# A change to a kernel

A Trainium2 kernel in raw Bass. Each change is traced through the code before it is run; then its result is given, and at the end why.

## The inputs

From the reference program:

~~~python
kernel_name = 'mk_macaron_d2_jaxref_r8_4ce686'
~~~

The reference program's inputs, by name, type and shape:

~~~text
L0_attn_x: float32 [16, 512, 128]
L0_attn_Wq_down: float32 [128, 1024]
L0_attn_Wk_down: float32 [128, 1024]
L0_attn_Wv_down: float32 [128, 1024]
L0_attn_Wq_up_c: float32 [64, 4]
L0_attn_Wq_up_e: float32 [64, 4]
L0_attn_Wk_up_c: float32 [64, 4]
L0_attn_Wk_up_e: float32 [64, 4]
L0_attn_Wv_up: float32 [64, 8]
L0_attn_Wc: float32 [128, 128]
L0_ffn_gamma_light: float32 [128]
L0_ffn_wq_light: float32 [128, 512]
L0_ffn_wkv_light: float32 [128, 1024]
L0_ffn_wo_light: float32 [512, 128]
L0_ffn_q_routing_token: float32 [128]
L0_ffn_kv_routing_token: float32 [128]
L0_ffn_gamma_heavy: float32 [128]
L0_ffn_wq_heavy: float32 [128, 512]
L0_ffn_wkv_heavy: float32 [1024, 128]
L0_ffn_wo_heavy: float32 [512, 128]
L1_attn_in_proj_weight: float32 [384, 128]
L1_attn_in_proj_bias: float32 [384]
L1_attn_logit_scale: float32 [16, 1, 1]
L1_attn_head_scale: float32 [16, 1, 1]
L1_attn_out_w: float32 [128, 128]
L1_attn_out_b: float32 [128]
L1_ffn_router_weight: float32 [64, 128]
L1_ffn_expert_bias: float32 [64]
L1_ffn_w1: float32 [64, 128, 64]
L1_ffn_w2: float32 [64, 64, 128]
L1_ffn_sw1: float32 [256, 128]
L1_ffn_sw2: float32 [128, 256]
~~~

## The kernel

This version passes the check below. Parts that the changes do not touch are left out, as marked.

~~~python
from contextlib import ExitStack
import numpy as np
import concourse.bass as bass
from concourse import mybir
F32 = mybir.dt.float32
BF16 = mybir.dt.bfloat16
I32 = mybir.dt.int32
U32 = mybir.dt.uint32
ALU = mybir.AluOpType
ACT = mybir.ActivationFunctionType
X_AX = mybir.AxisListType.X
P = 128
B, T, C = 16, 512, 128
TOK = B * T
NT = TOK // P
TPB = T // P
LN_EPS = 1e-5
HEADS, DH = 8, 64
PAIRS = HEADS // 2
HID = HEADS * DH
NQ, NKV = 128, 256
ITERS = 50
FETCH = 9.0 / 8.0
ROWS = 48
# ... lines 25 to 43 left out
def past(i, n):
    return not isinstance(i, int) or i >= n
# ... lines 46 to 52 left out
def router_prologue(nc, tag, x, scale_a, shift_b, s_rows, smax, na, logk, lw, w, ident, source=None, extra=()):
    PARTS = 4
    NPART = NT // PARTS
    with ExitStack() as ctx:
        A = Arena(nc, ctx, tag)
        rtok = A.sb("rtok", [P, 2])
        spot = A.sb("spot", [P, 2 * KV0 + ROWS])
        spots = [A.sb(f"spot{k}", [P, 2 * KV0 + ROWS], BF16) for k in range(3)]
# ... lines 61 to 63 left out
        wraw = A.sb("wraw", [P, 3, HID])
# ... lines 65 to 76 left out
        rwide = A.sb("rwide", [P, TPB, ROWS])
        dots = A.sb("dots", [ROWS, T])
        ps_t = [A.ps(f"ps_t{u}", [P, T]) for u in range(2)]
        ps_d = A.ps("ps_d", [ROWS, T])
        ps_m = A.ps("ps_m", [P, 2])
        ps_r = A.ps("ps_r", [ROWS, T])
        S = {n: A.sem(n) for n in ("rtok_in", "ident_in", "w_in", "filled", "mean_ps", "rcen_ready", "r_step", "spot_ready", "xT_ps", "xh_sb", "xl_sb", "d_ps",
                                   "dots_sb", "step", "var_ready", "std_ready", "nrm_ready", "rstd_ready", "wide_ready",
                                   "r_ps", "rows_ready")}
# ... lines 86 to 89 left out
        def _(sp):
# ... lines 91 to 93 left out
            if source is not None:
# ... lines 95 to 99 left out
            sp.dma_start(lw["wo"][:], w["wo_light"].rearrange("(p r) c -> r p c", r=P)).then_inc(S["w_in"], 16)
# ... lines 101 to 123 left out
        def _(pe):
# ... lines 125 to 129 left out
            def turn(b):
                if source is not None and b % (B // PARTS) == 0:
# ... lines 132 to 137 left out
            def dot(b):
# ... lines 139 to 142 left out
                for k in range(3):
                    nc.tensor.matmul(ps_d[:], spots[k][:, c0:c0 + ROWS], xh[b % 2][:], start=b == 0 and k == 0, stop=False)
                pe.wait_ge(S["xl_sb"], b + 1)
                nc.tensor.matmul(ps_d[:], spot[:, c0:c0 + ROWS], xl[b % 2][:], start=False, stop=b == B - 1).then_inc(S["d_ps"], 1)
# ... lines 147 to 172 left out
        def _(dve):
# ... lines 174 to 179 left out
            for b in range(B + 1):
                if b < B:
                    if source is not None and b % (B // PARTS) == 0:
# ... lines 183 to 215 left out
def router_end(nc, tag, scale_a, shift_b, s_rows, smax, na, logk, ident, st, dots):
    with ExitStack() as ctx:
# ... lines 218 to 226 left out
        wide = A.sb("wide", [P, TPB, ROWS])
        ps_r = A.ps("ps_r", [ROWS, T])
# ... lines 229 to 247 left out
        @block.vector
        def _(dve):
            ch = Chain(dve, step)
            col = lambda n: st[:, :, n:n + 1].rearrange("p n o -> p (n o)")
            ch.step(nc.vector.tensor_tensor(diff[:], col(1), col(4), ALU.subtract))
            nc.vector.tensor_tensor(ssq[:], col(2), col(5), ALU.add)
            ch.step(nc.vector.tensor_tensor(diff[:], diff[:], diff[:], ALU.mult))
            nc.vector.scalar_tensor_tensor(ssq[:], diff[:], C / 4.0, ssq[:], ALU.mult, ALU.add).then_inc(ssq_ready, 1)
            dve.wait_ge(ssq_ready, 1)
            nc.vector.tensor_scalar(var[:], ssq[:], 1.0 / C, LN_EPS, ALU.mult, ALU.add).then_inc(var_ready, 1)
            nc.vector.tensor_tensor(total[:], col(1), col(4), ALU.add)
            nc.vector.tensor_scalar(na[:], logk[:], -1.0, float(np.log(T)), ALU.mult, ALU.add)
            dve.wait_ge(std_ready, 1)
            nc.vector.reciprocal(rstd[:], std[:]).then_inc(rstd_ready, 1)
            dve.wait_ge(rstd_ready, 1)
            dve.wait_ge(filled, 1)
            by_batch = lambda t: t.rearrange("p (b j) -> p j b", j=TPB)
            nc.vector.tensor_tensor(wide[:, :, 0:B], by_batch(dots[:, 0]), by_batch(rstd[:]), ALU.mult)
            nc.vector.tensor_tensor(wide[:, :, KV0:KV0 + B], by_batch(dots[:, 1]), by_batch(rstd[:]), ALU.mult).then_inc(wide_ready, 1)
            dve.wait_ge(nrm_ready, 1)
            ch.step(nc.vector.tensor_tensor(t1[:], nrm[:], rstd[:], ALU.mult))
            ch.step(nc.vector.tensor_scalar(t1[:], t1[:], NORM_EPS, None, ALU.max))
            ch.step(nc.vector.reciprocal(t1[:], t1[:]))
            ch.step(nc.vector.scalar_tensor_tensor(scale_a[:], t1[:], float(C) ** 0.5, rstd[:], ALU.mult, ALU.mult))
            nc.vector.scalar_tensor_tensor(shift_b[:], total[:], -0.5, scale_a[:], ALU.mult, ALU.mult)
            dve.wait_ge(r_ps, 1)
            nc.vector.tensor_copy(s_rows[:], ps_r[:]).then_inc(rows_ready, 1)
            nc.vector.tensor_reduce(smax[:], ps_r[:], X_AX, ALU.max)
EXPERT_CONSTANTS = 13
def load_expert_constants(eng, w, c, sem):
    eng.dma_start(c["rT"][:], w["rT"]).then_inc(sem, 16)
    eng.dma_start(c["bias"][:], w["bias"].rearrange("(a b e) -> a b e", a=1, b=1).broadcast_to([P, 1, E])).then_inc(sem, 16)
    eng.dma_start(c["sw1T"][:], w["sw1T"]).then_inc(sem, 16)
    eng.dma_start(c["sw2T"][:], w["sw2T"].rearrange("(a r) c -> r a c", r=P)).then_inc(sem, 16)
    eng.dma_start(c["order"][:], w["order_tiles"]).then_inc(sem, 16)
    eng.dma_start(c["wbits"][:], w["bits_tiles"]).then_inc(sem, 16)
    eng.dma_start(c["pow2"][:], w["pow2"]).then_inc(sem, 16)
    eng.dma_start(c["back"][:], w["back"]).then_inc(sem, 16)
    eng.dma_start(c["mod8"][:], w["mod8"]).then_inc(sem, 16)
    eng.dma_start(c["div8"][:], w["div8"]).then_inc(sem, 16)
    eng.dma_start(c["own"][:], w["own"]).then_inc(sem, 16)
    eng.dma_start(c["later"][:], w["later"]).then_inc(sem, 16)
    eng.dma_start(c["spare"][:], w["spare"].rearrange("p (a j) -> p a j", a=1)).then_inc(sem, 16)
def light_attention(nc, tag, x, y, scale_a, shift_b, s_rows, smax, na, logk, route, lw, hw, w, ident, weff=None, consts=None):
    SM = DH ** -0.5
    VB = 4
    XR = 3
    wqkv, wo = lw["wqkv"], lw["wo"]
    with ExitStack() as ctx:
        A = Arena(nc, ctx, tag)
        xr = [A.sb(f"xr{n}", [P, C]) for n in range(XR)]
        xrT = A.sb("xrT", [P, P])
        qkT = A.sb("qkT", [P, 2, PAIRS, P])
        v = [A.sb(f"v{n}", [P, HEADS, DH]) for n in range(VB)]
        mx = A.sb("mx", [P, HEADS])
        ssub = A.sb("ssub", [P, HEADS, P])
        prob = [A.sb(f"prob{n}", [P, HEADS, P]) for n in range(2)]
        probT = A.sb("probT", [P, HEADS, P])
        rsum = A.sb("rsum", [P, HEADS])
        rec = [A.sb(f"rec{n}", [P, HEADS]) for n in range(2)]
        oT = A.sb("oT", [P, PAIRS, P])
        tmin = A.sb("tmin", [ROWS, T])
        eexp = A.sb("eexp", [ROWS, T])
        nm = A.sb("nm", [ROWS, 1])
        esum = A.sb("esum", [ROWS, 1])
        lsum = A.sb("lsum", [ROWS, 1])
        work = A.sb("work", [ROWS, T])
        vals = A.sb("vals", [ROWS, NKV // 8, 8])
        places = A.sb("places", [ROWS, NKV // 8, 8], U32)
        place = A.sb("place", [ROWS, NKV])
        one_minus = A.sb("one_minus", [ROWS, NKV])
        weight = A.sb("weight", [ROWS, NKV])
        hraw = A.sb("hraw", [P, 3 * HID])
        hgamma = A.sb("hgamma", [P, 1])
        if weff is not None:
            wdT = A.sb("wdT", [P, 3, AH // 2, C])
            wup = A.sb("wup", [P, 3, AD])
            up2 = A.sb("up2", [P, 3, 2, AD])
        ps_qk = A.ps("ps_qk", [P, 2, PAIRS, P])
        ps_v = A.ps("ps_v", [P, 512])
# ... lines 328 to 334 stand in the diff
            A.sem(n) for n in ("xrT_ps", "qk_ps", "v_ps", "s_ps", "pT_ps", "o_ps", "f_ps"))
        xrT_sb, qk_sb, v_sb, p_sb, pT_sb, oT_sb = (A.sem(n) for n in ("xrT_sb", "qk_sb", "v_sb", "p_sb", "pT_sb", "oT_sb"))
        nm_ready, tmin_ready, esum_ready, lsum_ready, na_ready = (
            A.sem(n) for n in ("nm_ready", "tmin_ready", "esum_ready", "lsum_ready", "na_ready"))
        u_ready, work_ready, top_ready = (A.sem(n) for n in ("u_ready", "work_ready", "top_ready"))
        place_ready, less_ready, weight_ready, rows_ps, rows_sb, hw_in = (
            A.sem(n) for n in ("place_ready", "less_ready", "weight_ready", "rows_ps", "rows_sb", "hw_in"))
        xr_stored, y_stored = [A.sem(f"xr_stored{n}") for n in range(XR)], A.sem("y_stored")
        const_in, la_in, up_ready, weff_ps = (A.sem(n) for n in ("const_in", "la_in", "up_ready", "weff_ps"))
        turned_clear, weff_sb = A.sem("turned_clear"), A.sem("weff_sb")
        block = ctx.enter_context(nc.Block())
        D0 = 3
        D1 = D0 + ITERS // 2
        RKV = NKV // 8
        E0 = D1 + RKV
        def windows(eng, body, between):
            for i in range(-1, NT + 3):
                descent = max(0, 2 * (i - D0) - 1) if D0 <= i < D1 else None
                body(i, i % VB, descent, i - D1 if D1 <= i < E0 else None)
                if i == E0 - 1:
                    between()
        def live(i, lag=0):
            return not isinstance(i, int) or 0 <= i - lag < NT
        def late(i, r):
            return r is not None or isinstance(i, int) and i >= D1
        def at(i, n):
# ... lines 361 to 381 stand in the diff
                    sp.dma_start(route["rows"][j // TPB].rearrange(TILES, p=P)[:, j % TPB], xr[j % XR][:]).then_inc(xr_stored[j % XR], 16)
                if j >= 5:
# ... lines 384 to 389 stand in the diff
            if consts is not None:
                sp.wait_ge(const_in, 16 * EXPERT_CONSTANTS)
            sp.wait_ge(hw_in, 64)
        @block.gpsimd
        def _(pool):
            if weff is not None:
                nc.gpsimd.memset(weff[:, 3:5], 0.0).then_inc(turned_clear, 1)
            def body(i, u, d, r):
                if live(i, 1):
                    pool.wait_ge(rec_ready, i)
                    pr, rc = prob[(u - 1) % 2], rec[(u - 1) % 2]
                    for n in range(2):
                        g = slice(PAIRS * n, PAIRS * n + PAIRS)
                        nc.gpsimd.tensor_tensor(pr[:, g], pr[:, g],
                                                rc[:, g].rearrange("p (h o) -> p h o", o=1).broadcast_to([P, PAIRS, P]),
                                                ALU.mult).then_inc(norm_ready, 1)
                if at(i, E0 + 1):
                    pool.wait_ge(work_ready, RKV + 1)
                    found = vals[:].rearrange("r n e -> r (n e)")
# ... lines 409 to 415 stand in the diff
                    for b in range(2):
                        gather_rows(nc, route, b)
            def between():
                pool.wait_ge(hw_in, 64)
                kv = hraw[:, HID:3 * HID].rearrange("p (h s d) -> p s h d", h=HEADS, s=2)
                nc.gpsimd.tensor_scalar(hw["wq"][:], hraw[:, 0:HID], hgamma[:, 0:1], None, ALU.mult)
                nc.gpsimd.tensor_scalar(hw["wk"][:].rearrange("p (h d) -> p h d", h=HEADS), kv[:, 0], hgamma[:, 0:1], None, ALU.mult)
                nc.gpsimd.tensor_scalar(hw["wv"][:].rearrange("p (h d) -> p h d", h=HEADS), kv[:, 1], hgamma[:, 0:1], None, ALU.mult)
            windows(pool, body, between)
        @block.tensor
        def _(pe):
            def body(i, u, d, r):
                if live(i):
                    pe.wait_ge(xrT_sb, i + 1)
                    if past(i, 1):
                        pe.wait_ge(qk_sb, i)
                    for t in range(2):
                        for p in range(PAIRS):
                            last = nc.tensor.matmul(ps_qk[:, t, p], wqkv[:, t, p * P:(p + 1) * P], xrT[:], start=True, stop=True)
                    last.then_inc(qk_ps, 1)
                if live(i, 3):
                    pe.wait_ge(oT_sb, i - 2)
                    if past(i, 4):
                        pe.wait_ge(y_ready, i - 3)
                    for p in range(PAIRS):
                        last = nc.tensor.matmul(ps_a[:, 2], oT[:, p], wo[:, p], start=p == 0, stop=p == PAIRS - 1)
                    last.then_inc(f_ps, 1)
                if live(i, 2):
                    if past(i, 3):
                        pe.wait_ge(pT_sb, 2 * i - 4)
                    for n in range(2):
                        pe.wait_ge(norm_ready, 2 * i - 3 + n)
                        for p in range(PAIRS):
                            last = nc.tensor.transpose(ps_t[:, n, p], prob[(u - 2) % 2][:, PAIRS * n + p], ident[:])
                        last.then_inc(pT_ps, 1)
                if live(i):
                    if past(i, 3):
                        pe.wait_ge(oT_sb, i - 2)
                    nc.tensor.matmul(ps_v[:], xrT[:], wqkv[:, 2, :], start=True, stop=True).then_inc(v_ps, 1)
                if live(i, -1):
                    pe.wait_ge(xr_ready, i + 2)
                    if past(i, 3):
                        pe.wait_ge(y_ready, i - 2)
                    nc.tensor.transpose(ps_a[:, 0], xr[(i + 1) % XR][:], ident[:]).then_inc(xrT_ps, 1)
                if live(i):
                    pe.wait_ge(qk_sb, i + 1)
                    if past(i, 1):
                        pe.wait_ge(sub_ready, i)
                    for p in range(PAIRS):
                        for s in range(2):
# ... lines 466 to 473 stand in the diff
                        for j in range(2):
                            last = nc.tensor.transpose(ps_rows[:, k, j], rows[:, j * P:(j + 1) * P], ident[0:ROWS, 0:ROWS])
                    last.then_inc(rows_ps, 1)
                if at(i, NT + 1) and weff is not None:
                    pe.wait_ge(la_in, 16 * 13)
                    pe.wait_ge(up_ready, 2)
                    pe.wait_ge(sub_ready, NT)
                    for n in range(3):
                        for p in range(AH // 2):
                            last = nc.tensor.matmul(ps_s[:, 0, n, 2 * AD * p:2 * AD * p + 2 * AD], wdT[:, n, p, :],
                                                    up2[:, n].rearrange("p s d -> p (s d)"), start=True, stop=True)
                    last.then_inc(weff_ps, 1)
                if live(i, 2):
                    pe.wait_ge(pT_sb, 2 * i - 2)
                    if live(i):
                        pe.wait_ge(v_sb, i + 1)
                    for p in range(PAIRS):
                        for s in range(2):
                            last = nc.tensor.matmul(ps_v[DH * s:DH * s + DH, p * P:(p + 1) * P], v[(u - 2) % VB][:, 2 * p + s],
                                                    probT[:, PAIRS * s + p], start=True, stop=True)
                    last.then_inc(o_ps, 1)
            windows(pe, body, lambda: None)
        @block.scalar
        def _(act):
            nc.scalar.preload_act_table_set("natural_log_exp_and_others")
            def make_xr(j):
                if past(j, XR):
                    act.wait_ge(xr_stored[j % XR], 16 * (j // XR))
                nc.scalar.activation(xr[j % XR][:], x[:, bass.ds(j, 1), :].rearrange("p o c -> p (o c)"), ACT.Identity,
                                     bias=shift_b[:, bass.ds(j, 1)], scale=scale_a[:, bass.ds(j, 1)]).then_inc(xr_ready, 1)
            def log_sum(d):
                act.wait_ge(tmin_ready, d + 1)
                nc.scalar.activation(eexp[:], tmin[:], ACT.Exp, bias=nm[:], accum_out=esum[:]).then_inc(esum_ready, 1)
                act.wait_ge(esum_ready, d + 1)
                nc.scalar.activation(lsum[:], esum[:], ACT.Ln).then_inc(lsum_ready, 1)
            def body(i, u, d, r):
                if live(i, 3):
                    act.wait_ge(o_ps, i - 2)
                    if past(i, 4):
                        act.wait_ge(f_ps, i - 3)
                    nc.scalar.copy(oT[:], ps_v[:].rearrange("p (a b) -> p a b", a=PAIRS)).then_inc(oT_sb, 1)
                if live(i, 1):
                    act.wait_ge(sub_ready, i)
# ... lines 517 to 529 stand in the diff
                        nc.scalar.copy(probT[:, PAIRS * n:PAIRS * n + PAIRS], ps_t[:, n]).then_inc(pT_sb, 1)
                if live(i):
                    act.wait_ge(v_ps, i + 1)
                    nc.scalar.copy(v[u][:], ps_v[:].rearrange("p (h d) -> p h d", h=HEADS)).then_inc(v_sb, 1)
                if live(i, -1):
                    act.wait_ge(xrT_ps, i + 2)
                    nc.scalar.copy(xrT[:], ps_a[:, 0]).then_inc(xrT_sb, 1)
                if live(i, -2) and late(i, r):
                    make_xr(i + 2)
                if d is not None and past(d, 1):
                    log_sum(d + 1)
                if at(i, D1):
                    act.wait_ge(u_ready, 1)
                    nc.scalar.activation(work[:], tmin[:], ACT.Exp).then_inc(work_ready, 1)
                if at(i, NT + 2) and weff is not None:
                    act.wait_ge(weff_ps, 1)
                    nc.scalar.copy(weff[:, 0:3], ps_s[:, 0, 0:3]).then_inc(weff_sb, 1)
            windows(act, body, lambda: None)
        @block.vector
        def _(dve):
            def make_xr(j):
                if past(j, XR):
                    dve.wait_ge(xr_stored[j % XR], 16 * (j // XR))
                nc.vector.scalar_tensor_tensor(xr[j % XR][:], x[:, bass.ds(j, 1), :].rearrange("p o c -> p (o c)"), scale_a[:, bass.ds(j, 1)],
                                               shift_b[:, bass.ds(j, 1)].broadcast_to([P, C]), ALU.mult, ALU.add).then_inc(xr_ready, 1)
            make_xr(0)
            def descend(d):
                if past(d, 1):
                    dve.wait_ge(na_ready, d)
                    nc.vector.nop(nofuse=True)
                nc.vector.tensor_scalar(nm[:], smax[:], na[:], -1.0, ALU.min, ALU.mult)
                nc.vector.tensor_scalar(tmin[:], s_rows[:], na[:], None, ALU.min).then_inc(tmin_ready, 1)
            def settle(d):
                dve.wait_ge(lsum_ready, d + 1)
                nc.vector.nop(nofuse=True)
                nc.vector.tensor_scalar(na[:], lsum[:], nm[:], logk[:], ALU.subtract, ALU.subtract).then_inc(na_ready, 1)
            def largest(r):
                dve.wait_ge(work_ready, r + 1)
                nc.vector.nop(nofuse=True)
                nc.vector.max(vals[:, r], work[:]).then_inc(top_ready, 1)
            def body(i, u, d, r):
                if live(i, 1):
                    dve.wait_ge(s_ps, i)
                    sc = ps_s[:].rearrange("p s a b -> p (s a) b")
                    nc.vector.tensor_reduce(mx[:], sc, X_AX, ALU.max).then_inc(mx_ready, 1)
                    dve.wait_ge(mx_ready, i)
                    if past(i, 2):
                        dve.wait_ge(p_sb, i - 1)
                    nc.vector.tensor_tensor(ssub[:], sc, mx[:].rearrange("p (h o) -> p h o", o=1).broadcast_to([P, HEADS, P]),
                                            ALU.subtract).then_inc(sub_ready, 1)
                if d is not None:
# ... lines 581 to 586 stand in the diff
                    dve.wait_ge(f_ps, i - 2)
                    j = i - 3
                    nc.vector.scalar_tensor_tensor(
                        y[:, bass.ds(j, 1), :].rearrange("p o c -> p (o c)"), ps_a[:, 2], 0.5,
                        x[:, bass.ds(j, 1), :].rearrange("p o c -> p (o c)"), ALU.mult, ALU.add).then_inc(y_ready, 1)
# ... lines 592 to 607 stand in the diff
                    nc.vector.tensor_scalar(tmin[:], s_rows[:], na[:], 0.0, ALU.subtract, ALU.min).then_inc(u_ready, 1)
                if r is not None:
                    if not past(r, 1):
                        largest(r)
                    dve.wait_ge(top_ready, r + 1)
                    nc.vector.nop(nofuse=True)
                    nc.vector.max_index(places[:, r], vals[:, r], work[:])
                    nc.vector.match_replace(work[:], vals[:, r], work[:], -1.0).then_inc(work_ready, 1)
                if at(i, E0 + 2) and weff is not None:
                    dve.wait_ge(la_in, 16 * 13)
                    nc.vector.memset(up2[:], 0.0).then_inc(up_ready, 1)
                    dve.wait_ge(up_ready, 1)
                    for s in range(2):
                        rows = slice(64 * s, 64 * s + 64)
                        last = nc.vector.tensor_copy(up2[rows, :, s], wup[rows])
                    last.then_inc(up_ready, 1)
                if at(i, NT + 2) and weff is not None:
                    dve.wait_ge(weff_sb, 1)
                    dve.wait_ge(turned_clear, 1)
                    for t in range(2):
                        straight, turned = (weff[:, k].rearrange("p (h d) -> p h d", h=AH) for k in (t, 3 + t))
                        for d in range(4, AD, 2):
                            nc.vector.tensor_scalar(turned[:, :, d:d + 1], straight[:, :, d + 1:d + 2], -1.0, None, ALU.mult)
                            nc.vector.tensor_copy(turned[:, :, d + 1:d + 2], straight[:, :, d:d + 1])
# ... lines 632 to 638 stand in the diff
            windows(dve, body, lambda: None)
def gather_rows(nc, route, b):
    for c, column in ((0, b), (1, KV0 + b), (2, KV0 + b)):
        nc.gpsimd.indirect_dma_start(out=route["xs"][b % 2][:, c, :], out_offset=None, in_=route["rows"][b][:, :],
                                     in_offset=bass.IndirectOffsetOnAxis(ap=route["index"][:, max(0, c - 1), column:column + 1], axis=0))\
            .then_inc(route["gathered"][b % 2], 16)
def heavy_attention(nc, tag, y, route, hw, ident, stats):
    SM = DH ** -0.5
    NS = NQ + NKV
    PH = PAIRS // 2
    with ExitStack() as ctx:
        A = Arena(nc, ctx, tag)
        wq, wk, wv, wo = hw["wq"], hw["wk"], hw["wv"], hw["wo"]
        xs, gathered, index, weight = route["xs"], route["gathered"], route["index"], route["weight"]
        xsT = A.sb("xsT", [P, NS])
        qT = A.sb("qT", [P, PAIRS, P])
        kT = A.sb("kT", [P, PAIRS, NKV])
        v = A.sb("v", [P, 2, HEADS, DH])
        mx = A.sb("mx", [P, 2, 2, PH])
        nmx = A.sb("nmx", [P, 2, 2, PH])
        prob = A.sb("prob", [P, 2, 2, PH, NKV])
        rsum = A.sb("rsum", [P, 2, 2, PH])
        rec = A.sb("rec", [P, 2, 2, PH])
        probT = A.sb("probT", [P, 2, 2, PH, 2, P])
        oT = A.sb("oT", [P, PAIRS, P])
        routed = [A.sb(f"routed{u}", [P, C]) for u in range(2)]
        ps_s = [A.ps(f"ps_s{n}", [P, 2, PH, NKV]) for n in range(2)]
        ps4 = A.ps("ps4", [P, 512])
        ps5 = A.ps("ps5", [P, 512])
        ps67 = A.ps("ps67", [P, 2, 512])
        S = {n: A.sem(n) for n in (
            "xs_ps", "q_ps", "k_ps", "v_ps", "s_ps", "pT_ps", "o_ps", "f_ps",
            "xs_sb", "q_sb", "k_sb", "v_sb", "p_sb", "pT_even", "pT_odd", "oT_sb", "f_sb",
            "mx_ready", "nmx_ready", "rec_ready", "norm_ready")}
        scattered = [A.sem(f"scattered{u}") for u in range(2)]
        y_in = [A.sem(f"y_in{u}") for u in range(2)]
        block = ctx.enter_context(nc.Block())
        def live(i, lag=0):
            return 0 <= i - lag < B
        @block.sync
        def _(sp):
            for b in range(B):
                sp.wait_ge(scattered[b % 2], 16 * (b // 2 + 1))
                sp.dma_start(y[:, TPB * b:TPB * b + TPB], route["out"][b].rearrange(TILES, p=P)).then_inc(y_in[b % 2], 16)
        @block.gpsimd
        def _(pool):
            for b in range(B):
                if b + 2 < B:
                    pool.wait_ge(S["xs_ps"], b + 1)
                    gather_rows(nc, route, b + 2)
                pool.wait_ge(S["f_sb"], b + 1)
                nc.gpsimd.indirect_dma_start(out=route["out"][b][:, :], out_offset=bass.IndirectOffsetOnAxis(ap=index[:, 0, b:b + 1], axis=0),
                                             in_=routed[b % 2][:, :], in_offset=None, compute_op=ALU.add,
                                             bounds_check=T - 1, oob_is_err=True).then_inc(scattered[b % 2], 16)
        @block.tensor
        def _(pe):
            def prob_turn(i, n):
                pe.wait_ge(S["norm_ready"], 2 * i + 1 + n)
                for s in range(2):
                    for p in range(PH):
                        for c in range(2):
                            last = nc.tensor.transpose(ps_s[n][:, s, p, c * P:(c + 1) * P], prob[:, n, s, p, c * P:(c + 1) * P],
                                                       ident[:])
                last.then_inc(S["pT_ps"], 1)
            for i in range(-1, B + 1):
                if live(i):
                    pe.wait_ge(S["q_sb"], i + 1)
                    pe.wait_ge(S["k_sb"], i + 1)
                    for n in range(2):
                        if i >= 1:
                            pe.wait_ge(S["pT_even"], 2 * i - 1 + n)
                            pe.wait_ge(S["pT_odd"], 2 * i - 1 + n)
                        for p in range(PH):
                            for s in range(2):
                                rows = slice(DH * s, DH * s + DH)
                                last = nc.tensor.matmul(ps_s[n][:, s, p], qT[rows, PH * n + p], kT[rows, PH * n + p],
                                                        start=True, stop=True)
                        last.then_inc(S["s_ps"], 1)
                if live(i, 1):
                    pe.wait_ge(S["oT_sb"], i)
                    if live(i):
                        pe.wait_ge(S["v_sb"], 2 * i + 2)
                    for p in range(PAIRS):
                        last = nc.tensor.matmul(ps5[:, 0:C], oT[:, p], wo[:, p], start=p == 0, stop=p == PAIRS - 1)
# ... lines 723 to 745 left out
                if live(i, -1):
                    for c, bank in enumerate((ps4, ps5)):
# ... lines 748 to 767 left out
        def _(act):
# ... lines 769 to 777 left out
            for i in range(-1, B + 1):
# ... lines 779 to 783 left out
                if live(i):
                    for c, bank in enumerate((ps4, ps5)):
                        act.wait_ge(S["v_ps"], 2 * i + 1 + c)
                        nc.scalar.activation(v[:, c], bank[:].rearrange("p (h d) -> p h d", h=HEADS), ACT.Copy,
                                             scale=weight[:, c, KV0 + i:KV0 + i + 1]).then_inc(S["v_sb"], 1)
# ... lines 789 to 804 left out
        def _(dve):
# ... lines 806 to 823 left out
            for i in range(0, B + 2):
# ... lines 825 to 827 left out
                if live(i, 1):
# ... lines 829 to 832 left out
                    nc.vector.tensor_scalar(routed[b % 2][:], ps5[:, 0:C], weight[:, 0, b:b + 1], 0.5, ALU.mult, ALU.mult)\
# ... lines 834 to 879 left out
AH, AL, AD = 16, 64, 8
# ... lines 881 to 890 left out
def stacked_attention(nc, tag, latent, y, scale_a, shift_b, w, image, ident, identb, stats, dots=None, joined=None, source=None):
# ... lines 892 to 897 left out
    with ExitStack() as ctx:
# ... lines 899 to 919 left out
        weff = joined if latent else A.sb("weff", [P, 5, C])
# ... lines 921 to 942 left out
        ps_a = A.ps("ps_a", [P, 512])
        ps_b = A.ps("ps_b", [P, 512])
        ps_c = A.ps("ps_c", [P, 512])
        ps_ab = ps_a[:].bitcast(BF16)
        S = {n: A.sem(n) for n in (
            "w_in", "zeroed", "weff_ready", "setup",
            "xn_step", "xn_ready", "xnT_ps", "xnT_sb", "q_ps", "rope_t", "roped", "r1_step",
            "part_ready", "store_done", "load0", "load1", "s1_ps", "s1_used", "s2_ps", "p_sb", "masked", "pv_ps", "o_sb", "otr_ps",
            "rec_ready", "yt_ready", "yT_ps", "yT_sb", "out_ps", "out_done", "v_ps", "v_sb", "m_step", "m_ready", "straight_ps", "shifted",
            "mT_ps", "mT_sb", "mrow0", "mrow1", "rtok_in", "rows_in", "n_step", "var_ready", "log_ready", "scale_ready", "shift_ready", "r_step", "rcen_ready", "dot_step", "qb_ready", "sum_ps", "floored", "ln_ready", "ls_ready")}
        load = (S["load0"], S["load1"])
        mrow = (S["mrow0"], S["mrow1"])
        def load_weights(sp):
# ... lines 956 to 961 left out
            else:
                sp.dma_start(weff[:, 0:3], w["winT"].rearrange("c (n m) -> c n m", n=3)).then_inc(S["w_in"], 16)
# ... lines 964 to 1025 left out
        def live(i, lag=0):
            return not isinstance(i, int) or 0 <= i - lag < B
        @block.sync
        def _(sp):
# ... lines 1030 to 1060 left out
            def load_half(i, u, g):
                if past(i, 0):
                    sp.wait_ge(S["s2_ps"], UB * i + UB // 2 * (g + 1))
                for t, stack in enumerate((qs[u], ks[u])):
# ... lines 1065 to 1078 left out
        def _(pool):
# ... lines 1080 to 1136 left out
            def route_dots(b, part):
# ... lines 1138 to 1150 left out
                for k, half in ((1, 64), (2, 32)) if part == 1 else ((3, 16), (4, 8), (5, 4), (6, 2), (7, 1)):
                    pool.wait_ge(S["dot_step"], n + k)
                    nc.gpsimd.nop(nofuse=True)
                    low, high = rows[:, :, 0:half], rows[:, :, half:2 * half]
                    to = low if half > 1 else dots[:, :, TPB * b:TPB * b + TPB].rearrange("p r (j o) -> p r j o", o=1)
                    if half == 1:
# ... lines 1157 to 1213 left out
        def _(pe):
# ... lines 1215 to 1254 left out
            def pv_blocks(b, u, q, blks):
                for blk in blks:
                    for j in range(4):
                        if not latent:
                            at = slice(blk * P, (blk + 1) * P)
                            last = nc.tensor.matmul(ps_o[32 * j:32 * j + 32, at], v[u][:, blk, 4 * q + j, :],
                                                    prob[q % 2][:, j, at], start=True, stop=True)
# ... lines 1262 to 1269 left out
            def otr(b, q):
                pe.wait_ge(S["o_sb"], 4 * b + q + 1)
                wait_a(b, q)
                for j in range(TPB):
                    last = nc.tensor.transpose(ps_a[:, j * P:(j + 1) * P], oT[:, j * P:(j + 1) * P], ident[:])
# ... lines 1275 to 1310 left out
            def project(b, u, t):
# ... lines 1312 to 1314 left out
                nc.tensor.matmul(ps_b[:], weff[:, t], xnT[u][:], start=True, stop=True)\
                    .then_inc(S["straight_ps" if latent else "q_ps"], 1)
            def project_turned(b, u, t):
# ... lines 1318 to 1321 left out
                nc.tensor.matmul(ps_c[:], weff[:, 3 + t], xnT[u][:], start=True, stop=True).then_inc(S["q_ps"], 1)
            def project_v(b, u, part):
                for j in range(2 * part, 2 * part + 2):
                    last = nc.tensor.matmul(ps_c[:, j * P:(j + 1) * P], xnT[u][:, j * P:(j + 1) * P], weff[:, 2], start=True, stop=True)
                if part:
                    last.then_inc(S["v_ps"], 1)
            def turn_y(b):
# ... lines 1329 to 1331 left out
                for j in range(TPB):
                    last = nc.tensor.transpose(ps_a[:, j * P:(j + 1) * P], yt[:, j].rearrange("p h d -> p (h d)"), ident[:])
# ... lines 1334 to 1464 left out
        def _(act):
# ... lines 1466 to 1502 left out
            def turned_y(i):
# ... lines 1504 to 1506 left out
                nc.scalar.copy(yT[:], ps_a[:]).then_inc(S["yT_sb"], 1)
# ... lines 1508 to 1555 left out
            def make_xn(b, tiles=range(TPB)):
                if not latent and isinstance(b, int) and b * TPB in BOUNDS and tiles[0] == 0:
                    act.wait_ge(S["shift_ready"], BOUNDS.index(b * TPB) + 1)
# ... lines 1559 to 1578 left out
        def _(dve):
# ... lines 1580 to 1670 left out
            def normalise(b, q):
                n = 4 * b + q
                dve.wait_ge(S["otr_ps"], n + 1)
                o = ps_a[:].rearrange("p (j h d) -> p j h d", j=TPB, h=4)
# ... lines 1675 to 1720 left out
            def place(i, u, q, n):
# ... lines 1722 to 1727 left out
                if m and m > 1 and k in (2, 5, 7, 10):
                    part_math(m, ((2, 5, 7, 10).index(k),))
# ... lines 1730 to 1772 left out
GRP = TOK // 16
BIG = 1e30
def moe_block(nc, tag, runs, x, scale_a, shift_b, turned, w, table, lists, xo, ident, stats, c, free=None):
    XR, OR, GR = 3, 3, 3
    rows_of = RUNS if runs else TILES
    with ExitStack() as ctx:
# ... lines 1779 to 1785 left out
        xn = [A.sb(f"xn{u}", [P, TPB, C]) if free is None else free[:, u].rearrange("p (j c) -> p j c", j=TPB) for u in range(XR)]
# ... lines 1787 to 1796 left out
        key = A.sb("key", [P, GRP])
# ... lines 1798 to 1816 left out
        earlier = unused[:, 12 * P:21 * P].rearrange("p (j k) -> p j k", j=3)
# ... lines 1818 to 1835 left out
        S = {n: A.sem(n) for n in (
            "c_in", "w_in", "cleared", "xn_pool", "xn_act", "xnT_ps", "xnT_sb", "l_ps", "score_ready", "pick_ready", "step",
            "mask_ready", "tot_ready", "rec_ready", "probs_ready", "h_ps", "h_sb", "o_ps", "ob_ready", "base_ready", "pad_stored", "g_ps",
            "left_ready", "lists_stored", "tb_in", "spread_ready", "v_ps", "gidx_ready", "sidx_ready", "same_ready", "xs_ps", "xs_sb",
            "eh_ps", "eh_sb", "y_ps", "y_sb", "c_ps", "c_sb")}
# ... lines 1841 to 1866 left out
        def _(sp):
# ... lines 1868 to 1876 left out
            for s in range(B):
# ... lines 1878 to 1880 left out
                if early(s) is not None:
# ... lines 1882 to 1897 left out
        def _(pool):
# ... lines 1899 to 1921 left out
            for s in range(B + 3):
# ... lines 1923 to 1926 left out
                if s < B and early(s) is not None:
# ... lines 1928 to 2123 left out
        def _(dve):
# ... lines 2125 to 2150 left out
            ch.step(nc.vector.scalar_tensor_tensor(key[:], ps_g[:], 0.0, order[:], ALU.is_gt, ALU.mult))
            ch.step(nc.vector.tensor_tensor(key[:], key[:], ps_g[:], ALU.add))
            largest(first, key[:])
# ... lines 2154 to 2203 left out
def routed_ffn(nc, tag, x, y, a, b, logk, w, ident, tables, stats, lw, dots=None, source=None, extra=(), weff=None, consts=None):
    with ExitStack() as ctx:
        A = Arena(nc, ctx, tag)
        s_rows = A.sb("s_rows", [ROWS, T])
        smax = A.sb("smax", [ROWS, 1])
        na = A.sb("na", [ROWS, 1])
        route = dict(index=A.sb("index", [P, 2, ROWS], U32), weight=A.sb("weight", [P, 2, ROWS]),
                     xs=[A.sb(f"xs{u}", [P, 3, C]) for u in range(2)], gathered=[A.sem(f"gathered{u}") for u in range(2)],
                     rows=tables[0], out=tables[1])
        hw = dict(wq=A.sb("hwq", [P, HID]), wk=A.sb("hwk", [P, HID]), wv=A.sb("hwv", [P, HID]), wo=A.sb("hwo", [P, PAIRS, C]))
        if dots is None:
# ... lines 2215 to 2217 left out
        light_attention(nc, tag + "l", x, y, a, b, s_rows, smax, na, logk, route, lw, hw, w, ident, weff, consts)
        heavy_attention(nc, tag + "h", y, route, hw, ident, stats)
def macaron_block(nc, w, out):
# ... lines 2221 to 2225 left out
    with ExitStack() as ctx:
# ... lines 2227 to 2229 left out
        logk = A.sb("logk", [ROWS, 1])
# ... lines 2231 to 2233 left out
        consts = dict(
# ... lines 2235 to 2239 left out
        with nc.Block() as block:
            @block.gpsimd
            def _(pool):
                nc.gpsimd.memset(logk[0:KV0, :], float(np.log(np.float32(min(NQ * FETCH, T)))))
                nc.gpsimd.memset(logk[KV0:ROWS, :], float(np.log(np.float32(min(NKV * FETCH, T)))))
        with ExitStack() as shared:
            W = Arena(nc, shared, "fw")
            lw = dict(wqkv=W.sb("wqkv", [P, 3, HID]), wo=W.sb("wo", [P, PAIRS, C]))
            dots = W.sb("dots", [P, 2, NT])
            weff = W.sb("weff", [P, 5, C])
            with ExitStack() as inner:
                x = Arena(nc, inner, "g1").sb("x", [P, NT, C])
                routed_ffn(nc, "f1", x, y, a, b, logk, w, ident, tables, stats, lw, None, w["x"],
                           [(ident, w["ident"]), (identb, w["identb"])], weff, consts)
            stacked_attention(nc, "la", True, y, a, b, w, image, ident, identb, stats, dots, weff)
            with ExitStack() as inner:
                x = Arena(nc, inner, "g2").sb("x", [P, NT, C])
                routed_ffn(nc, "f2", y, x, a, b, logk, w, ident, tables, stats, lw, dots)
                moe_block(nc, "m1", False, x, a, b, y, w, table, lists, mid, ident, stats, consts, lw["wqkv"])
        stacked_attention(nc, "ca", False, y, a, b, w, image, ident, identb, stats, None, None, mid[0:TOK, :])
        with ExitStack() as inner:
            turned = Arena(nc, inner, "g4").sb("turned", [P, NT, C])
            moe_block(nc, "m2", True, y, a, b, turned, w, table, lists, out, ident, stats, consts)
def shape_constants():
    bf16 = mybir.dt.np(BF16)
    half = AD // 2
    inv = (1.0 / np.float32(10000.0) ** (np.arange(0, half, 2, dtype=np.float32) / np.float32(half))).astype(np.float32)
# ... lines 2267 to 2270 left out
    cos[:, half:] = np.cos(angles).T
    sin[:, half:] = np.sin(angles).T
# ... lines 2273 to 2278 left out
    orders, gather_bits = {}, {}
# ... lines 2280 to 2283 left out
        orders[name] = order.reshape(P, GRP)
# ... lines 2285 to 2301 left out
def kernel(**inputs):
# ... lines 2303 to 2309 left out
    arrays = dict(
        x=get("L0_attn_x").reshape(TOK, C),
        wq_light=get(f + "wq_light"), wkv_light=get(f + "wkv_light"), wo_light=get(f + "wo_light"), gamma_light=get(f + "gamma_light"),
        wq_heavy=get(f + "wq_heavy"), wkvT_heavy=turn(f + "wkv_heavy"), wo_heavy=get(f + "wo_heavy"), gamma_heavy=get(f + "gamma_heavy"),
        rtokT=np.ascontiguousarray(np.stack([get(f + "q_routing_token"), get(f + "kv_routing_token")]).T),
        rtok=np.stack([get(f + "q_routing_token"), get(f + "kv_routing_token")]),
        qdT=heads(turn(l + "Wq_down"), AL), kdT=heads(turn(l + "Wk_down"), AL), vdT=turn(l + "Wv_down"),
        qc=get(l + "Wq_up_c"), qe=get(l + "Wq_up_e"), kc=get(l + "Wk_up_c"), ke=get(l + "Wk_up_e"), vu=get(l + "Wv_up"), wc=get(l + "Wc"),
# ... lines 2318 to 2327 left out
~~~

## The check

Each version is built for the chip and then run in the instruction-level simulator with its race detector on. The run must end, and the outputs must be finite and agree with the reference within bounds. A version can fail by a data race, a semaphore race, a deadlock, NaN or inf, wrong values, a read of memory that it has not written, or a refusal by the build. The simulator fills memory that was never written with NaN and refuses most reads of bytes that still belong to an earlier tile.

## Change 1, to the kernel above

~~~diff
--- before.py
+++ after.py
@@ -328,7 +328,7 @@
         ps_s = A.ps("ps_s", [P, 2, PAIRS, P])
         ps_t = A.ps("ps_t", [P, 2, PAIRS, P])
         ps_a = A.ps("ps_a", [P, 4, P])
-        ps_rows = ps_qk[:, 0].rearrange("p a b -> p (a b)")[:, 0:4 * ROWS].rearrange("p (k j r) -> p k j r", k=2, j=2)
+        ps_rows = ps_a[:, 1:4:2, 0:2 * ROWS].rearrange("p k (j r) -> p k j r", j=2)
         xr_ready, mx_ready, sub_ready = A.sem("xr_ready"), A.sem("mx_ready"), A.sem("sub_ready")
         sum_ready, rec_ready, norm_ready, y_ready = (A.sem(n) for n in ("sum_ready", "rec_ready", "norm_ready", "y_ready"))
         xrT_ps, qk_ps, v_ps, s_ps, pT_ps, o_ps, f_ps = (
@@ -361,21 +361,6 @@
             return isinstance(i, int) and i == n
         @block.sync
         def _(sp):
-            sp.dma_start(hraw[:, 0:HID], w["wq_heavy"]).then_inc(hw_in, 16)
-            sp.dma_start(hraw[:, HID:3 * HID], w["wkvT_heavy"]).then_inc(hw_in, 16)
-            sp.dma_start(hgamma[:], w["gamma_heavy"].rearrange("(c o) -> c o", o=1)).then_inc(hw_in, 16)
-            sp.dma_start(hw["wo"][:], w["wo_heavy"].rearrange("(p r) c -> r p c", r=P)).then_inc(hw_in, 16)
-            if weff is not None:
-                for n, key in enumerate(("qdT", "kdT", "vdT")):
-                    sp.dma_start(wdT[:, n], w[key].rearrange("(a r) c -> r a c", r=P)).then_inc(la_in, 16)
-                for s in range(2):
-                    half = wup[64 * s:64 * s + 64]
-                    for n, (k0, k1) in enumerate((("qc", "qe"), ("kc", "ke"))):
-                        sp.dma_start(half[:, n, 0:4], w[k0]).then_inc(la_in, 16)
-                        sp.dma_start(half[:, n, 4:8], w[k1]).then_inc(la_in, 16)
-                    sp.dma_start(half[:, 2, :], w["vu"]).then_inc(la_in, 16)
-            if consts is not None:
-                load_expert_constants(sp, w, consts, const_in)
             for j in range(NT + 5):
                 if j < NT:
                     sp.wait_ge(xr_ready, j + 1)
@@ -384,6 +369,22 @@
                     k = j - 5
                     sp.wait_ge(y_ready, k + 1)
                     sp.dma_start(route["out"][k // TPB].rearrange(TILES, p=P)[:, k % TPB], y[:, k]).then_inc(y_stored, 16)
+                if j == 2:
+                    sp.dma_start(hraw[:, 0:HID], w["wq_heavy"]).then_inc(hw_in, 16)
+                    sp.dma_start(hraw[:, HID:3 * HID], w["wkvT_heavy"]).then_inc(hw_in, 16)
+                    sp.dma_start(hgamma[:], w["gamma_heavy"].rearrange("(c o) -> c o", o=1)).then_inc(hw_in, 16)
+                    sp.dma_start(hw["wo"][:], w["wo_heavy"].rearrange("(p r) c -> r p c", r=P)).then_inc(hw_in, 16)
+                if j == 4 and weff is not None:
+                    for n, key in enumerate(("qdT", "kdT", "vdT")):
+                        sp.dma_start(wdT[:, n], w[key].rearrange("(a r) c -> r a c", r=P)).then_inc(la_in, 16)
+                if j in (6, 8) and weff is not None:
+                    half = wup[64 * (j // 8):64 * (j // 8) + 64]
+                    for n, (k0, k1) in enumerate((("qc", "qe"), ("kc", "ke"))):
+                        sp.dma_start(half[:, n, 0:4], w[k0]).then_inc(la_in, 16)
+                        sp.dma_start(half[:, n, 4:8], w[k1]).then_inc(la_in, 16)
+                    sp.dma_start(half[:, 2, :], w["vu"]).then_inc(la_in, 16)
+                if j == 11 and consts is not None:
+                    load_expert_constants(sp, w, consts, const_in)
             sp.wait_ge(y_stored, 16 * NT)
             for n in range(XR):
                 sp.wait_ge(xr_stored[n], 16 * len(range(n, NT, XR)))
@@ -409,7 +410,7 @@
                     nc.gpsimd.tensor_scalar(one_minus[:], found, -1.0, 1.0, ALU.mult, ALU.add).then_inc(less_ready, 1)
                     pool.wait_ge(less_ready, 1)
                     nc.gpsimd.tensor_tensor(weight[:], found, one_minus[:], ALU.add).then_inc(weight_ready, 1)
-                if at(i, NT + 2):
+                if at(i, E0 + 4):
                     pool.wait_ge(rows_sb, 1)
                     for n in range(XR):
                         pool.wait_ge(xr_stored[n], 16 * len(range(n, 2 * TPB, XR)))
@@ -466,8 +467,7 @@
                             rows = slice(DH * s, DH * s + DH)
                             last = nc.tensor.matmul(ps_s[:, s, p], qkT[rows, 0, p], qkT[rows, 1, p], start=True, stop=True)
                     last.then_inc(s_ps, 1)
-                if at(i, NT):
-                    pe.wait_ge(qk_sb, NT)
+                if at(i, E0 + 2):
                     pe.wait_ge(place_ready, 1)
                     pe.wait_ge(weight_ready, 1)
                     for k, rows in enumerate((place, weight)):
@@ -517,13 +517,13 @@
                     if past(i, 3):
                         act.wait_ge(pT_ps, 2 * i - 4)
                     nc.scalar.activation(prob[(u - 1) % 2][:], ssub[:], ACT.Exp, scale=SM).then_inc(p_sb, 1)
+                if d is not None:
+                    log_sum(d)
                 if live(i):
                     act.wait_ge(qk_ps, i + 1)
                     if past(i, 1):
                         act.wait_ge(s_ps, i)
                     nc.scalar.copy(qkT[:], ps_qk[:]).then_inc(qk_sb, 1)
-                if d is not None:
-                    log_sum(d)
                 if live(i, 2):
                     for n in range(2):
                         act.wait_ge(pT_ps, 2 * i - 3 + n)
@@ -581,6 +581,8 @@
                     if past(d, 1):
                         settle(d - 1)
                     descend(d)
+                if live(i, -2) and not late(i, r):
+                    make_xr(i + 2)
                 if r is not None and past(r, 1):
                     largest(r)
                 if live(i, 3):
@@ -592,16 +594,14 @@
                 if live(i, 1):
                     dve.wait_ge(p_sb, i)
                     nc.vector.tensor_reduce(rsum[:], prob[(u - 1) % 2][:], X_AX, ALU.add).then_inc(sum_ready, 1)
+                if d is not None and past(d, 1):
+                    settle(d)
+                    descend(d + 1)
+                if live(i, 1):
                     dve.wait_ge(sum_ready, i)
                     if past(i, 3):
                         dve.wait_ge(norm_ready, 2 * i - 4)
                     nc.vector.reciprocal(rec[(u - 1) % 2][:], rsum[:]).then_inc(rec_ready, 1)
-                if live(i, -2) and not late(i, r):
-                    dve.wait_ge(xrT_ps, i + 2)
-                    make_xr(i + 2)
-                if d is not None and past(d, 1):
-                    settle(d)
-                    descend(d + 1)
                 if at(i, D1):
                     settle(ITERS - 2)
                     dve.wait_ge(na_ready, ITERS - 1)
@@ -632,7 +632,7 @@
                 if at(i, E0):
                     dve.wait_ge(work_ready, RKV + 1)
                     nc.vector.tensor_copy(place[:], places[:].rearrange("r n e -> r (n e)")).then_inc(place_ready, 1)
-                if at(i, NT + 1):
+                if at(i, E0 + 3):
                     dve.wait_ge(rows_ps, 1)
                     nc.vector.tensor_copy(route["index"][:], ps_rows[:, 0])
                     nc.vector.tensor_copy(route["weight"][:], ps_rows[:, 1]).then_inc(rows_sb, 1)
~~~

### Trace

1. Hunks, in order.
- a. `ps_rows` moves from `ps_qk[:, 0]` to `ps_a[:, 1:4:2, 0:96]`.
- b, c. The SP weight loads move into the `j` loop at j = 2, 4, 6, 8, 11; semaphores `hw_in`, `la_in`, `const_in`.
- d. Pool gathers move from window 66 to E0+4.
- e. The PE row transposes move from window 64 to E0+2; the wait on `qk_sb` goes.
- f. ACT `log_sum(d)` moves ahead of the `qkT` copy.
- g. DVE `make_xr(i + 2)` moves earlier; its `dve.wait_ge(xrT_ps, i + 2)` goes. `settle(d)`, `descend(d + 1)` move between the `rsum` reduce and the reciprocal.
- h. The DVE copies out of `ps_rows` move from window 65 to E0+3.

Constants: NT = 64, D0 = 3, D1 = 28, RKV = 32, E0 = 60. The new windows are 62 (PE), 63 (DVE), 64 (Pool), all inside `range(-1, 67)`.

2. SP loads. `hw_in` gets 4 × 16 = 64. `la_in` gets 3 + 5 + 5 = 13 loads, matching `16 * 13`; `j // 8` is 0 for j = 6 and 1 for j = 8, so both halves of `wup` are filled. The readers wait for the full counts at windows 59, 62 and 65. Reaching j = 11 needs only `xr_ready` 12 and `y_ready` 7, which do not depend on these loads. No cycle forms.

3. The removed `xrT_ps` wait: can `make_xr(j)` overwrite a slot still being read? With j = i+2 it writes `xr[j % 3]`, whose last tenant is tile j−3 = i−1. The store of that tile is covered by `xr_stored[j % XR]`, which stays. PE transposed that tile in its window i−2, raising `xrT_ps` to i. For i = 1, j = 3, slot 0, tile 0: DVE has passed `dve.wait_ge(s_ps, 1)` at the top of window 1. The scores of tile 0 needed `qk_sb` 1, hence `qk_ps` 1, `xrT_sb` 1 and `xrT_ps` 1. The same chain gives `xrT_ps` ≥ i at every i up to 27. Windows −1 and 0 write tiles 1 and 2 into fresh slots. The write-after-read is closed by `s_ps`.

4. `xr_ready` passes from DVE to ACT: can ACT's increment stand in for DVE's? DVE makes tile 29 in window 27; ACT makes tile 30 in window 28 after `act.wait_ge(xrT_ps, 30)`, which needs `xr_ready` 30, reached only by DVE's 30 increments. In windows −1 and 0, tiles 0, 1, 2 are now issued without the old throttle, but one FIFO engine increments, so the count still names the tile.

5. Descent reorder: is there a cycle? Window i = 4, d = 1. DVE: `settle(0)`, `descend(1)` giving `tmin_ready` 2, `make_xr(6)`, wait `f_ps` 2, wait `p_sb` 4, `settle(1)` waiting `lsum_ready` 2, `descend(2)`, reciprocal. ACT: `p_sb` 4, then `log_sum(1)` waiting `tmin_ready` 2, which DVE gives before any of those waits except `lsum_ready` 1, given in window 3. `f_ps` 2 needs `oT_sb` 2, first in ACT's window 4. `log_sum(2)` at ACT's window end needs `tmin_ready` 3; `descend(2)` depends on nothing later in ACT's window. `rec_ready` i now follows `settle(d)`, and is first needed by Pool in window i, whose `norm_ready` PE needs in window i+1. Window 27, d = 47, runs alike. `rsum` is still guarded by `dve.wait_ge(sum_ready, i)`. This part holds.

6. The new `ps_rows`. `ps_a` is [128, 4, 128] fp32: 512 values, 2 KiB per partition, the size of one bank; the eight PSUM banks are taken by 2 + 1 + 2 + 2 + 1. The view takes slots 1 and 3, columns 128–223 and 384–479. Slots 0 and 2 belong to the `xr` transpose and the output projection, so no bytes overlap. PE writes all four [128, 48] pieces before `rows_ps`, so nothing unwritten is read. The bytes are disjoint but the bank and all four quadrants are shared. The Trainium skill, "PSUM — Partial Sum Buffer", states that two engines on one bank and quadrant at once collide even at disjoint columns, reads against reads included.

7. The passing code guards this bank as a whole. PE's `xr` transpose waits `y_ready` i−2, the DVE read of slot 2, although it writes slot 0. PE's projection follows `pe.wait_ge(xrT_sb, i + 1)`, the ACT read of slot 0. Do the new accesses get such guards?

8. PE row transposes, window 62, against DVE. In window 62 PE waited `y_ready` 60 before the transpose of tile 63, so DVE's window-62 read of slot 2 is done. DVE's next read of slot 2 waits `f_ps` 61, from PE's window 63, later in matmul order. Closed against DVE.

9. PE row transposes against ACT. PE's window 62 runs `nc.tensor.transpose(ps_a[:, 0], xr[(i + 1) % XR][:], ident[:]).then_inc(xrT_ps, 1)`, giving 64. ACT's window 62 then does `act.wait_ge(xrT_ps, i + 2)` and `nc.scalar.copy(xrT[:], ps_a[:, 0])`, giving `xrT_sb` 64. Between its transpose and the row transposes PE waits `qk_sb` 63, `sub_ready` 62, `place_ready` 1, `weight_ready` 1. ACT raises `qk_sb` 63 early in window 62, before its `probT`, `v` and `xrT` copies. `sub_ready` 62 comes from the top of DVE's window 62. `place_ready` is from DVE's window 60, `weight_ready` from Pool's window 61. None follows `xrT_sb` 64, which PE first awaits in window 63. In the other direction, ACT's copy waits on nothing that follows `rows_ps`. PE's writes into slots 1 and 3 and ACT's read of slot 0 of one bank are unordered.

10. DVE copies, window 63, at the end of the body after `rows_ps` 1. ACT's last slot-0 read precedes them through `f_ps` 61. PE's window 64 projection into `ps_a[:, 2]` waits `oT_sb` 62 and `y_ready` 61. DVE raises `y_ready` 61 in window 63, before the copies out of `ps_rows`. PE never waits on `rows_sb`. `oT_sb` 62 comes from ACT's window 64 through `o_ps` 62, which needs `norm_ready` from `rec_ready` 62, DVE's window 62. So the projection of tile 61 and DVE's reads of slots 1 and 3 form a second unordered pair on the bank. The written-bits do no harm: the projection group runs whole on PE, beginning with `start=p == 0`.

11. Remaining places. The dropped `qk_sb` wait guarded `ps_qk`, no longer written here. Pool's window 64 waits `rows_sb` 1 and `xr_stored` for tiles 0–7, the two batches gathered. `rows_sb` comes from DVE's window 63, which needs Pool only through window 62; Pool's `norm_ready` for window 65 does not exist, as `live(65, 1)` is false. No deadlock.

12. Weighing. Counts, slots and wait cycles close in steps 2 to 5 and 11. Steps 9 and 10 leave two accesses by different engines to the `ps_a` bank with no semaphore chain either way, on every schedule. The first met is PE's row transposes against ACT's `xrT` copy in window 62. The forecast is a PSUM bank conflict reported as a data race.

Verdict before the run: it fails with a data race (chance of passing: 14 in 100).

### Result

The version failed with a data race.

~~~text
PsumBankConflict: PSUM bank conflict (core 0): Activation READ(f1l_ps_a) and the earlier PE WRITE(f1l_ps_a) both use PSUM bank 7, partitions 0-31, and nothing orders them: the earlier instruction is PE instruction #2479 and engine Activation is only synchronized with PE instructions through #2468.
Prior Instruction I-4253 :  PE Matmult out=[dt.float32@f1l_ps_a_set+384:[[512, 128], [1, 48]]] in=[dt.float32@g_ident_set:[[128, 48], [1, 48]], dt.float32@f1l_weight_set:[[256, 48], [1, 128]]] start_tensor_calc=True stop_tensor_calc=True is_transpose=True tile_size=(64, 128) tile_position=(0, 0) 
Current Instruction I-5716 : ACT TensorCopy wait:S[f1l_xrT_ps]>=64 out=[dt.float32@f1l_xrT_set:[[128, 128], [1, 128]]] in=[dt.float32@f1l_ps_a_set:[[512, 128], [1, 128]]]  update:S[f1l_xrT_sb]++1
~~~

## Trying a fix

Step 9 found it: PE #2479 writes `ps_a` slot 3 (offset 384), while ACT's slot-0 read, waiting `xrT_ps` 64, is synchronized only through PE #2468. Step 10's pair shares the slip. PE needs `xrT_sb` 64 before the row transposes and `rows_sb` 1 before window 64's projection.

~~~diff
--- before.py
+++ after.py
@@ -439,4 +439,6 @@
                     if past(i, 4):
                         pe.wait_ge(y_ready, i - 3)
+                    if at(i, E0 + 4):
+                        pe.wait_ge(rows_sb, 1)
                     for p in range(PAIRS):
                         last = nc.tensor.matmul(ps_a[:, 2], oT[:, p], wo[:, p], start=p == 0, stop=p == PAIRS - 1)
@@ -469,4 +471,5 @@
                     last.then_inc(s_ps, 1)
                 if at(i, E0 + 2):
+                    pe.wait_ge(xrT_sb, NT)
                     pe.wait_ge(place_ready, 1)
                     pe.wait_ge(weight_ready, 1)
~~~

ACT's 64th `xrT` copy now precedes the row transposes, and both DVE copies precede the next projection. The risk is deadlock. ACT reaches that copy with `pT_ps` 122, `v_ps` 63 and `xrT_ps` 64, all issued earlier by PE. DVE's window 63 needs `s_ps` 63, `f_ps` 61 and `p_sb` 63, none from PE's window 64. Both waits therefore resolve; what remains is a fault hidden in the reordered descent or loads. Chance of passing: 88 in 100.

The patched version passed the check.

The pass confirms that `pe.wait_ge(xrT_sb, NT)` closes the reported pair and that neither new wait deadlocks in the simulator; nothing was run on a chip. The patch cures the fault and keeps every move of the change. It gives up the overlap of PE's later work with ACT's last `xrT` copy and with the DVE copies. The `rows_sb` wait answers step 10's pair, which no run tested alone.

## Why change 1 failed

The deciding rule is that of the Trainium skill, "PSUM — Partial Sum Buffer": two engines on one bank and quadrant collide even at disjoint columns. Before the change `ps_rows` lay in `ps_qk[:, 0]`, where `pe.wait_ge(qk_sb, NT)` followed ACT's last read. A chip would be harmed whenever the two accesses overlap in time: that page reports a collision error and mostly wrong data for a colliding reader (not run).

The trace in hindsight. Step 9 decided it. Step 6 rested on the left-out `Arena` for bank placement; the message confirms the shared bank.

Step 11 is off by one: "needs Pool only through window 62". DVE's window 63 needs `norm_ready` 2·63 − 4 = 122 and `weight_ready`, both from Pool's window 61. The no-deadlock finding stands.

Step 10's second pair, the tile 61 projection against the DVE copies, recounts as unordered. No run reported it: the simulator stopped earlier, and the patched version orders it. Step 4 puts tile 0 in the wrong place: `make_xr(0)` runs before window −1 and never had the throttle, so windows −1 and 0 issue only tiles 1 and 2. Its finding on `xr_ready` stands. Steps 2, 3 and 5 recount as stated, and the patched version passed with the hunks of steps 2 to 5 in place.

To carry over. When a PSUM view moves into unused columns of an occupied bank, or its writes move to another window, list every other engine's access to that bank in the same 32-partition quadrants and find a semaphore chain for each pair; disjoint columns order nothing.
